# A change to a kernel

A Trainium2 kernel in raw Bass. Each change is traced through the code before it is run; then its result is given, and at the end why.

## The inputs

The reference program's inputs, by name, type and shape:

~~~text
x: float32 [2048, 256]
adj: float32 [2048, 2048]
L0_gnn_weight: float32 [256, 256]
L2_gnn_Wq: float32 [256, 256]
L2_gnn_bq: float32 [256]
L2_gnn_Wk: float32 [256, 256]
L2_gnn_bk: float32 [256]
L2_gnn_Wv: float32 [256, 256]
L2_gnn_bv: float32 [256]
L3_gnn_Wks: float32 [8, 256, 64]
L3_gnn_Wqs: float32 [8, 256, 64]
L3_gnn_Wvs: float32 [8, 256, 64]
L3_gnn_Wo: float32 [8, 64, 256]
~~~

## The kernel

This version passes the check below. Parts that the changes do not touch are left out, as marked.

~~~python
import concourse.bass as bass
from concourse import mybir
from contextlib import ExitStack
F32 = mybir.dt.float32
F32R = mybir.dt.float32r
I32 = mybir.dt.int32
ALU = mybir.AluOpType
ACT = mybir.ActivationFunctionType
AX = mybir.AxisListType
P = 128
N = 2048
D = 256
TILES = N // P
DC = D // P
BLK = 512
CHUNKS = N // BLK
SUB = BLK // P
HELD = 4
HEADS = 8
KD = 64
HK = HEADS * KD
LN_EPS = 1e-5
EDGE_EPS = 1e-12
ATT_SCALE = float(D) ** -0.5
HEAD_SCALE = float(KD) ** -0.5
IDENTITY_BIAS = 0.01
MASK_VAL = 1e16
LOWEST = -3.0e38
Z_LAG = 3
FLAG_STEPS = 10
NORMS_BOUND = (1e8 / (D * HEAD_SCALE)) ** 2
def active(t, lag, count=TILES):
    return not isinstance(t, int) or lag <= t < count + lag
def wait(eng, sem, value):
    if not isinstance(value, int) or value > 0:
        eng.wait_ge(sem, value)
def own_instruction(eng, held):
    eng.sem_inc(held, 1)
def over_tiles(eng, step, lag=0, count=TILES, peel=2, slots=2, tail=0):
    for t in range(peel):
        step(t, t % slots)
    with eng.Fori(peel // slots, (count - tail) // slots) as group:
        for s in range(slots):
            step(group * slots + s, s)
    for t in range(count - tail, count + lag):
        step(t, t % slots)
def loaded(t, s, slots=2):
    return (t - s) * (16 // slots) + 16
def tile_cols(t):
    return bass.ds(t * P, P)
def f32(ap):
    return ap.bitcast(F32)
def build(nc, x, xT, adj, adjT, adj_diag, w0, wqT, bq, wkT, bk, wvT, bv, hwk, hwq, hwv, hwvT, hwo, hwo_rows,
          ident_in, out):
    with ExitStack() as ctx:
        def sb(name, shape, dt=F32):
            return ctx.enter_context(nc.sbuf_tensor(name, shape, dt))
        def sem(name):
            return ctx.enter_context(nc.semaphore(name))
        X = sb("X", [P, TILES, D])
        XT = sb("XT", [P, DC, N])
        opA_hi = sb("opA_hi", [P, TILES, D], F32R)
        opA_lo = sb("opA_lo", [P, TILES, D], F32R)
        with nc.sbuf_tensor("opB_hi", [P, TILES, D], F32R) as opB_hi, \
                nc.sbuf_tensor("opB_lo", [P, TILES, D], F32R) as opB_lo, \
                nc.sbuf_tensor("edges", [P, CHUNKS, BLK], F32R) as edges:
            pass
        X2 = sb("X2", [P, TILES, D])
        incidences = sb("incidences", [P, 2, N])
        heads = sb("heads", [P, N])
        keyT_hi = sb("keyT_hi", [P, DC, N], F32R)
        keyT_lo = sb("keyT_lo", [P, DC, N], F32R)
        raw = sb("raw", [P, 2, N])
        part_hi = sb("part_hi", [P, CHUNKS, BLK], F32R)
        part_lo = sb("part_lo", [P, CHUNKS, BLK], F32R)
        w0_sb = sb("w0_sb", [P, DC, D])
        wqT_sb = sb("wqT_sb", [P, DC, D])
        wkT_sb = sb("wkT_sb", [P, DC, D])
        wvT_sb = sb("wvT_sb", [P, DC, D])
        bq_sb = sb("bq_sb", [P, DC])
        bk_sb = sb("bk_sb", [P, DC])
        bv_sb = sb("bv_sb", [P, D])
        stage = sb("stage", [P, 2, HK * D // P])
        wvo_sb = sb("wvo_sb", [P, DC, D])
        ident = sb("ident", [P, P])
        ident_r = sb("ident_r", [P, P], F32R)
        ones = sb("ones", [P, P])
        ones_r = sb("ones_r", [P, 1], F32R)
# ... lines 89 to 102 left out
        redge = sb("redge", [P, TILES])
# ... lines 104 to 115 left out
        xT_tile = sb("xT_tile", [P, 2, DC, P])
# ... lines 117 to 131 left out
        psum = ctx.enter_context(nc.psum_tensor("psum", [P, 8, BLK], F32))
# ... lines 133 to 142 left out
        held_columns = bank[0][:, 0:2]
        edges_flat = edges[:, :, :].rearrange("p q n -> p (q n)")
        xw_out = [bank[(v + 2) % 4][:, 0:D] for v in range(4)]
        wvo_out = [bank[3][:, c * D:(c + 1) * D] for c in range(DC)]
        totals = bank[2][0:1, 0:4]
        acc_weighted = [wide[:, s, 0:D] for s in range(2)]
        rc_out = [wide[:, 2 + s, 0:P] for s in range(2)]
        inc = [incidences[:, k, :] for k in range(2)]
        HALF = N // 2
        xT_out1 = bank[0][:, 0:D].rearrange("p (c q) -> p c q", c=DC)
        key_out = bank[1][:, 0:D].rearrange("p (c q) -> p c q", c=DC)
        value_out = bank[2][:, 0:D]
        q_out = bank[3][:, 0:D].rearrange("p (c q) -> p c q", c=DC)
        xT_out2 = bank[3][:, D:2 * D].rearrange("p (c q) -> p c q", c=DC)
        attended = bank[2][:, 0:D]
        mixed = bank[2][:, D:2 * D]
        mixed_last = wide[:, 0, 0:D]
        def mixed_of(u):
            return mixed_last if isinstance(u, int) and u >= TILES - 3 else mixed
        ident_in_sem, x_in = sem("ident_in"), [sem(f"x_in{k}") for k in range(2)]
        xT_in, w_in, stage_vo_in, stage_qk_in = (sem(n) for n in ("xT_in", "w_in", "stage_vo_in", "stage_qk_in"))
        row_in = [sem(f"row_in{s}") for s in range(4)]
        row_summed, row_counted = sem("row_summed"), sem("row_counted")
        held_lo_done, held_summed, held_row, held_column, held_taken = (
            sem(n) for n in ("held_lo", "held_summed", "held_row", "held_column", "held_taken"))
        dve_held, pe_held = sem("dve_held"), sem("pe_held")
        consts, ones_ready, ident_ready = sem("consts"), sem("ones_ready"), sem("ident_ready")
        xw_done, wvo_ps, wvo_ready = sem("xw_done"), sem("wvo_ps"), sem("wvo_ready")
        norms_done, degree_step, flag_step = sem("norms_done"), sem("degree_step"), sem("flag_step")
        deg1_done, dinv_done, rcount_done = sem("deg1_done"), sem("dinv_done"), sem("rcount_done")
        z_hi, z_lo, totals_done = sem("z_hi"), sem("z_lo"), sem("totals_done")
        def named(prefix, names):
            return {n: sem(f"{prefix}_{n}") for n in names.split()}
        L0 = named("l0", "in0 in1 hi lo chunk_used acc branch y stats mv veps rstd xn")
        L1 = named("l1", "in0 in1 rc_diag rc_ps heads inc acc y stats mv veps rstd xn rows "
                         "signs xT_ps xT xT_all key_ps key_hi key_lo value_ps value value_hi value_lo")
        L2 = named("l2", "in0 in1 q_ps qf q_hi q_lo scores masked mx nmax exp tr_ps w_hi w_lo attended "
                         "rsum y stats mv veps rstd xn rows xT_ps xT xT_all mixed "
                         "y3 stats3 mv3 veps3 rstd3 out stored0 stored1")
        G = named("l3", "weights key_ps key_hi key_lo value_ps value_hi value_lo adj_in q_ps qf q_hi q_lo "
                        "scores penalty taken masked mx exp tr_ps w_hi w_lo attended rsum head head_t_ps head_t mixed "
                        "added stats mv veps rstd normed stored0 stored1 zeroed")
        head_wq, head_wk, head_wv = (stage[:, 0, k * DC * KD:(k + 1) * DC * KD].rearrange("p (c k) -> p c k", c=DC)
                                     for k in range(3))
        head_wo = stage[0:KD, 1, 0:D]
        head_key_hi, head_key_lo = keyT_hi[0:KD, 0, :], keyT_lo[0:KD, 0, :]
        head_value_hi, head_value_lo = opA_hi[:, :, 0:KD], opA_lo[:, :, 0:KD]
        head_qf, head_q_hi, head_q_lo = qf[0:KD, 0, :], q_hi[0:KD, 0, :], q_lo[0:KD, 0, :]
        head_key_out = wide[0:KD, :, :]
        head_value_out = [bank[2 + k][:, :].rearrange("p (t k) -> p t k", t=TILES // 2) for k in range(2)]
        head_q_out = bank[3][0:KD, 0:P]
        head_attended = bank[2][:, 0:KD]
        head_padded = vf[:, 0:P]
        head_T_out, head_T = bank[3][:, 0:P], qf[:, 1, :]
        head_mixed = bank[2][:, 0:D]
        scores_sb, adj_sb = raw[:, 0, :], raw[:, 1, :]
        def needed(eng):
            eng.wait_ge(flag_step, FLAG_STEPS)
            return eng.value_load(flag_int[0:1, 0:1], min_val=0, max_val=2 * N * N + 1) >= 1
        def heads_and_tiles(eng, per_head, per_tile):
            with eng.Fori(0, HEADS) as h:
                per_head(h)
                with eng.Fori(0, TILES) as t:
                    per_tile(h * TILES + t, t)
        def operand_tiles(t, s):
            if not isinstance(t, int) or t > HELD + 2:
                return [(t - Z_LAG, (s - Z_LAG) % 4)]
            return [(v, v) for v in {HELD: (0,), HELD + 1: (1,), HELD + 2: (2, 3)}.get(t, ())]
        def next_split(t, s):
            if not isinstance(t, int) or HELD + 2 <= t < TILES:
                return [(t - HELD, s, q) for q in range(CHUNKS)]
            return [(0, 0, q) for q in range(CHUNKS)] if t == 0 else [None] * CHUNKS
        def late_split(t):
            return [(1, 1, q) for q in range(CHUNKS) if t == q + 1] if isinstance(t, int) else []
        def score_order(u):
            return (0, 2, 1, 3) if isinstance(u, int) and u == 0 else range(CHUNKS)
# ... lines 219 to 222 left out
        def _(sp):
            def rows(t, s):
                wait(sp, row_summed, t - 3)
                wait(sp, row_counted, t - 3)
                held = isinstance(t, int) and t < HELD
                sp.dma_start(row_slot[s], (adjT if held else adj)[tile_cols(t), :]).then_inc(row_in[s], 16)
            over_tiles(sp, rows, peel=4, slots=4)
            def blocks0(n, s):
                if isinstance(n, int) and n < 2:
                    sp.wait_ge(row_summed, TILES - 3 + n)
                    sp.wait_ge(row_counted, TILES - 3 + n)
                wait(sp, L0["lo"], (n - 1) * CHUNKS)
                sp.dma_start(raw[:, s, :], adjT[tile_cols(n + HELD), :]).then_inc(L0[f"in{s}"], 16)
                if isinstance(n, int) and n < 2:
                    sp.wait_ge(row_summed, TILES - 1 + n)
                    sp.wait_ge(row_counted, TILES - 1 + n)
                    half = slice(n * TILES // 2, (n + 1) * TILES // 2)
                    sp.dma_start(X[:, half, :], x[:, half, :]).then_inc(x_in[n], 16)
                if isinstance(n, int) and n == 1:
                    for dst, src in later_weights:
                        sp.dma_start(dst, src).then_inc(w_in, 16)
            over_tiles(sp, blocks0, count=TILES - HELD)
            def blocks1(t, s):
                if isinstance(t, int) and t < 2:
                    sp.wait_ge(L0["lo"], (TILES - HELD - 1 + t) * CHUNKS)
                wait(sp, L1["inc"], (t - 1) * 2)
                wait(sp, L1["signs"], t - 1)
                sp.dma_start(raw[:, s, :], adjT[tile_cols(t), :]).then_inc(L1[f"in{s}"], 16)
            over_tiles(sp, blocks1)
            def attention(t, s):
                if active(t, 4):
                    u = t - 4
                    sp.wait_ge(L2["out"], u + 1)
                    sp.dma_start(out[tile_cols(u), :], out_tile[:, s, :]).then_inc(L2[f"stored{s}"], 16)
                if active(t, 0):
                    if isinstance(t, int) and t < 2:
                        sp.wait_ge(L1["inc"], (TILES - 1 + t) * 2)
                        sp.wait_ge(L1["signs"], TILES - 1 + t)
                    wait(sp, L2["tr_ps"], (t - 1) * CHUNKS)
                    sp.dma_start(raw[:, s, :], adj[tile_cols(t), :]).then_inc(L2[f"in{s}"], 16)
            over_tiles(sp, attention, lag=4, peel=4)
            for s in range(2):
                sp.wait_ge(L2[f"stored{s}"], 16 * TILES // 2)
            with sp.If(needed(sp)):
                def weights(h):
                    sp.wait_ge(G["added"], h * TILES + 1)
                    for dst, src in ((head_wq, hwq), (head_wk, hwk), (head_wv, hwv)):
                        sp.dma_start(dst, src.rearrange("p (c h k) -> p c h k", c=DC, h=HEADS)[:, :, h, :])\
                            .then_inc(G["weights"], 16)
                    sp.dma_start(head_wo, hwo_rows[bass.ds(h * KD, KD), :]).then_inc(G["weights"], 16)
                def adjacency(n, t):
                    sp.wait_ge(G["taken"], n + 1)
                    sp.dma_start(adj_sb, adj[tile_cols(t), :]).then_inc(G["adj_in"], 16)
                heads_and_tiles(sp, weights, adjacency)
                with sp.Fori(0, TILES // 2) as pair:
                    for s in range(2):
                        sp.wait_ge(G["normed"], pair * 2 + s + 1)
                        sp.dma_start(out[tile_cols(pair * 2 + s), :], out_tile[:, s, :])\
                            .then_inc(G[f"stored{s}"], 16)
                for s in range(2):
                    sp.wait_ge(G[f"stored{s}"], 16 * TILES // 2 + 16)
        @block.gpsimd
        def _(pool):
            nc.gpsimd.memset(minus_half[:, :], -0.5).then_inc(consts, 1)
            nc.gpsimd.memset(ones[:, :], 1.0).then_inc(consts, 1)
            nc.gpsimd.memset(sums[:, :], 0.0).then_inc(consts, 1)
            nc.gpsimd.memset(ln_eps[:, :], LN_EPS).then_inc(consts, 1)
            nc.gpsimd.memset(below_one[:, :], -(1.0 - 2.0 ** -24)).then_inc(consts, 1)
            pool.wait_ge(consts, 5)
            def degree(t, s):
                one = bass.ds(t, 1)
                if isinstance(t, int) and t < HELD:
                    pool.wait_ge(held_taken, t + 1)
                else:
                    pool.wait_ge(row_summed, t + 1)
                nc.gpsimd.tensor_tensor(deg1[:, one], deg[:, one], ones[:, 0:1], ALU.add).then_inc(deg1_done, 1)
                pool.wait_ge(deg1_done, t + 1)
                nc.gpsimd.tensor_tensor(dinv[:, one], deg1[:, one], minus_half[:, 0:1], ALU.pow)\
                    .then_inc(dinv_done, 1)
            over_tiles(pool, degree, peel=HELD)
            pool.wait_ge(degree_step, 1)
            nc.gpsimd.tensor_tensor(rcount[:, :], count_safe[:, :], minus_half[:, :], ALU.pow)\
                .then_inc(rcount_done, 1)
            def norm_scale(L, t, s):
                pool.wait_ge(L["mv"], t + 1)
                nc.gpsimd.tensor_tensor(veps[:, s, :], mv[:, s, 1:2], ln_eps[:, :], ALU.add).then_inc(L["veps"], 1)
                pool.wait_ge(L["veps"], t + 1)
                nc.gpsimd.tensor_tensor(rstd[:, s, :], veps[:, s, :], minus_half[:, 0:1], ALU.pow)\
                    .then_inc(L["rstd"], 1)
            def keep_rows(L, t, s):
                pool.wait_ge(L["xn"], t + 1)
                nc.gpsimd.tensor_copy((X2 if L is L1 else X)[:, t, :], xn[:, s, :]).then_inc(L["rows"], 1)
            def step0(t, s):
                norm_scale(L0, t, s)
            over_tiles(pool, step0)
            def step1(t, s):
                norm_scale(L1, t, s)
                keep_rows(L1, t, s)
                pool.wait_ge(L1["xT"], t + 1)
                nc.gpsimd.tensor_copy(XT[:, :, tile_cols(t)], xT_tile[:, s, :, :]).then_inc(L1["xT_all"], 1)
            over_tiles(pool, step1)
            def step2(t, s):
                if active(t, 1):
                    u = t - 1
                    pool.wait_ge(L2["mv3"], u + 1)
                    nc.gpsimd.tensor_tensor(veps3[:, :], mv3[:, 1:2], ln_eps[:, :], ALU.add)\
                        .then_inc(L2["veps3"], 1)
                    pool.wait_ge(L2["veps3"], u + 1)
                    nc.gpsimd.tensor_tensor(rstd3[:, :], veps3[:, :], minus_half[:, 0:1], ALU.pow)\
                        .then_inc(L2["rstd3"], 1)
                if active(t, 0):
                    norm_scale(L2, t, s)
                    keep_rows(L2, t, s)
                if active(t, 1):
                    u = t - 1
                    pool.wait_ge(L2["xT"], u + 1)
                    nc.gpsimd.tensor_copy(XT[:, :, tile_cols(u)], xT_tile[:, 1 - s, :, :]).then_inc(L2["xT_all"], 1)
            over_tiles(pool, step2, lag=1)
            with pool.If(needed(pool)):
                with pool.Fori(0, TILES) as t:
                    pool.wait_ge(G["mv"], t + 1)
                    nc.gpsimd.tensor_tensor(veps3[:, :], mv3[:, 1:2], ln_eps[:, :], ALU.add).then_inc(G["veps"], 1)
                    pool.wait_ge(G["veps"], t + 1)
                    nc.gpsimd.tensor_tensor(rstd3[:, :], veps3[:, :], minus_half[:, 0:1], ALU.pow)\
                        .then_inc(G["rstd"], 1)
        @block.scalar
        def _(act):
# ... lines 350 to 356 left out
            def degree(t, s):
                if isinstance(t, int) and t < HELD:
                    act.wait_ge(row_in[s], loaded(t, s, 4))
                    nc.scalar.activation(held_hi[t], row_slot[s], ACT.Copy).then_inc(row_summed, 1)
                elif active(t, 0):
                    act.wait_ge(row_in[s], loaded(t, s, 4))
                    wait(act, row_summed, t)
                    nc.scalar.activation(sign_out[:, :], row_slot[s], ACT.Copy,
# ... lines 365 to 376 left out
            def head_diagonal(t, s):
                wait(act, L1["rc_ps"], t - 1)
                nc.scalar.activation(diag_rc[:, s, :], ident[:, :], ACT.Copy, scale=rcount[:, bass.ds(t, 1)])\
                    .then_inc(L1["rc_diag"], 1)
            over_tiles(act, degree, lag=Z_LAG, peel=8, slots=4)
            act.wait_ge(row_summed, TILES)
            def weight_norms():
                act.wait_ge(L1["signs"], 4)
                act.wait_ge(stage_qk_in, 32)
                for s in range(2):
                    wait(act, norms_done, s)
                    nc.scalar.activation(sign_out[:, 0:HK * DC], stage[:, s, :], ACT.Square,
                                         accum_out=sums[:, 1 + s:2 + s]).then_inc(norms_done, 1)
                act.wait_ge(norms_done, 2)
            def split_hi(L, t, s, q):
                if q == 0:
                    act.wait_ge(L[f"in{s}"], loaded(t, s))
                wait(act, L["chunk_used"], (t - 1) * CHUNKS + q + 1)
                nc.scalar.activation(part_hi[:, q, :], raw[:, s, q * BLK:(q + 1) * BLK], ACT.Copy)\
                    .then_inc(L["hi"], 1)
            def step0(t, s):
                if isinstance(t, int) and t == HELD:
                    act.wait_ge(rcount_done, 1)
                    for k in range(2):
                        head_diagonal(k, k)
                for chunk in next_split(t, s):
                    if chunk:
                        split_hi(L0, *chunk)
                if isinstance(t, int) and 1 <= t <= HELD:
                    u = t - 1
                    act.wait_ge(L0["acc"], u + 1)
                    wait(act, L0["y"], u)
                    nc.scalar.activation(branch[:, :], held_acc[u], ACT.Relu, scale=dinv[:, u:u + 1])\
                        .then_inc(L0["branch"], 1)
                for chunk in late_split(t):
                    split_hi(L0, *chunk)
                if isinstance(t, int) and t == 1:
                    act.wait_ge(wvo_ready, DC)
                    for k, src in ((0, hwq), (1, hwk)):
                        act.dma_start(stage[:, k, :], src).then_inc(stage_qk_in, 16)
            over_tiles(act, step0, lag=2, peel=HELD + 2)
            act.wait_ge(w_in, 16 * len(later_weights))
            def queries_hi(t):
                act.wait_ge(L2["qf"], DC * (t + 1))
                wait(act, L2["scores"], t * CHUNKS)
                nc.scalar.activation(q_hi[:, :, :], qf[:, :, :], ACT.Copy).then_inc(L2["q_hi"], 1)
            def step1(t, s):
                for q in range(CHUNKS):
                    if q == 1 and isinstance(t, int) and t == TILES + 1:
                        queries_hi(0)
                    if q == 0 and active(t, 3):
                        w = t - 3
                        act.wait_ge(L1["xT_ps"], w + 1)
                        wait(act, L1["value_ps"], w - 1)
                        wait(act, L1["xT_all"], w - 1)
                        nc.scalar.activation(xT_tile[:, 1 - s, :, :], xT_out1, ACT.Copy).then_inc(L1["xT"], 1)
                    if q == 1 and active(t, 0):
                        act.wait_ge(L1[f"in{s}"], loaded(t, s))
                        wait(act, L1["signs"], t)
                        nc.scalar.activation(sign_out[:, :], raw[:, s, :], ACT.Sign, bias=below_one[:, :],
                                             accum_out=signs[:, bass.ds(t, 1)]).then_inc(L1["signs"], 1)
                    if q == 1 and active(t, 0, TILES - 2):
                        head_diagonal(t + 2, s)
                    if q == 2 and active(t, 3):
                        w = t - 3
                        act.wait_ge(L1["key_ps"], w + 1)
                        for c in range(DC):
                            nc.scalar.activation(keyT_hi[:, c, tile_cols(w)], key_out[:, c, :], ACT.Identity,
                                                 bias=bk_sb[:, c:c + 1]).then_inc(L1["key_hi"], 1)
                        act.wait_ge(L1["value"], w + 1)
                        nc.scalar.activation(opA_hi[:, w, :], vf[:, :], ACT.Copy).then_inc(L1["value_hi"], 1)
                if isinstance(t, int) and t == 3:
                    weight_norms()
            over_tiles(act, step1, lag=3, peel=4, tail=2)
            def weights_hi(u, q):
                act.wait_ge(L2["tr_ps"], u * CHUNKS + q + 1)
                wait(act, L2["attended"], (u - 1) * CHUNKS + q + 1)
                nc.scalar.activation(part_hi[:, q, :], bank[q % 2][:, :], ACT.Copy).then_inc(L2["w_hi"], 1)
            def step2(t, s):
                if active(t, 2):
                    weights_hi(t - 2, 0)
                    weights_hi(t - 2, 1)
                if isinstance(t, int) and t == 1:
                    queries_hi(1)
                if active(t, 1):
                    u = t - 1
                    act.wait_ge(L2["nmax"], u + 1)
                    wait(act, L2["rsum"], u - 1)
                    nc.scalar.activation(raw[:, 1 - s, :], raw[:, 1 - s, :], ACT.Exp, bias=nmax[:, 1 - s, :],
                                         accum_out=wsum[:, 1 - s, :]).then_inc(L2["exp"], 1)
                if active(t, 0) and not (isinstance(t, int) and t < 2):
                    queries_hi(t)
                if active(t, 2):
                    weights_hi(t - 2, 2)
                if active(t, 3):
                    u = t - 3
                    act.wait_ge(L2["xT_ps"], u + 1)
                    wait(act, L2["mixed"], u - 1)
                    wait(act, L2["xT_all"], u - 1)
                    act.wait_ge(L2["qf"], DC * (t + 1) if active(t, 0) else DC * TILES)
                    nc.scalar.activation(xT_tile[:, 1 - s, :, :], xT_out2, ACT.Copy).then_inc(L2["xT"], 1)
                if active(t, 2):
                    weights_hi(t - 2, 3)
            over_tiles(act, step2, lag=3, peel=4)
            with act.If(needed(act)):
                def head_operands(h):
                    act.wait_ge(G["key_ps"], h + 1)
                    nc.scalar.activation(head_key_hi, head_key_out, ACT.Copy).then_inc(G["key_hi"], 1)
                    act.wait_ge(G["value_ps"], h + 1)
                    for k in range(2):
                        nc.scalar.activation(head_value_hi[:, k * TILES // 2:(k + 1) * TILES // 2, :],
                                             head_value_out[k], ACT.Copy).then_inc(G["value_hi"], 1)
# ... lines 489 to 501 left out
        def _(dve):
            def held_to_row(r):
                dve.wait_ge(held_summed, r + 1)
                nc.vector.tensor_reduce(out=held_rows, in_=held_rows_out.rearrange("p w (k i) -> p w i k", i=P),
                                        axis=AX.X, op=ALU.add).then_inc(held_row, 1)
            def held_to_columns(r):
                dve.wait_ge(held_column, r + 1)
                nc.vector.tensor_copy(deg_count[:, :, r], held_columns).then_inc(held_taken, 1)
            def degree(t, s):
# ... lines 511 to 517 left out
                elif active(t, 0):
                    dve.wait_ge(row_in[s], loaded(t, s, 4))
                    wait(dve, row_counted, t)
                    nc.vector.tensor_scalar(part_lo[:, :, :].rearrange("p q n -> p (q n)"), row_slot[s], 0.0, 0.0,
# ... lines 522 to 534 left out
            nc.vector.tensor_scalar(count_safe[:, :], count[:, :], EDGE_EPS ** 2, None, ALU.max)\
                .then_inc(degree_step, 1)
            def split_lo(L, t, s, q):
                dve.wait_ge(L["hi"], t * CHUNKS + q + 1)
                nc.vector.tensor_tensor(part_lo[:, q, :], raw[:, s, q * BLK:(q + 1) * BLK], f32(part_hi[:, q, :]),
                                        ALU.subtract).then_inc(L["lo"], 1)
            def statistics(L, u, b):
                dve.wait_ge(L["y"], u + 1)
                nc.vector.bn_stats(stats[:, b, :], ysum[:, b, :]).then_inc(L["stats"], 1)
                dve.wait_ge(L["stats"], u + 1)
                wait(dve, L["rstd"], u - 1)
                own_instruction(dve, dve_held)
                nc.vector.bn_aggr(mv[:, b, :], stats[:, b, :]).then_inc(L["mv"], 1)
            def norm(L, u, b):
                dve.wait_ge(L["rstd"], u + 1)
                if L is not L0:
                    wait(dve, L["rows"], u - 1)
                normed = X[:, u, :] if L is L0 else xn[:, b, :]
                nc.vector.tensor_scalar(normed, ysum[:, b, :], mv[:, b, 0:1], rstd[:, b, :],
                                        ALU.subtract, ALU.mult).then_inc(L["xn"], 1)
            def incidence(t, s, k):
                cols = slice(k * HALF, (k + 1) * HALF)
                part = raw[:, s, cols]
                if k == 0:
                    dve.wait_ge(L1[f"in{s}"], loaded(t, s))
                    dve.wait_ge(L1["rc_ps"], t + 1)
                nc.vector.scalar_tensor_tensor(
                    heads[:, cols].rearrange("p (j i) -> p j i", i=P), part.rearrange("p (j i) -> p j i", i=P), 0.0,
                    rc_out[s].rearrange("p (o i) -> p o i", o=1).broadcast_to([P, HALF // P, P]),
                    ALU.is_gt, ALU.mult).then_inc(L1["heads"], 1)
                dve.wait_ge(L1["heads"], t * 2 + k + 1)
                nc.vector.tensor_tensor(inc[s][:, cols], part, heads[:, cols], ALU.add).then_inc(L1["inc"], 1)
            def step0(t, s):
                for q, chunk in enumerate(next_split(t, s)):
                    if chunk:
                        split_lo(L0, *chunk)
                    if q == 1 and active(t, 2):
                        norm(L0, t - 2, s)
                if isinstance(t, int) and t == TILES:
                    incidence(0, 0, 0)
                if active(t, 1):
                    b, u = 1 - s, t - 1
                    if not (isinstance(u, int) and u < HELD):
                        dve.wait_ge(L0["acc"], u + 1)
                        wait(dve, L0["y"], u)
                        nc.vector.tensor_scalar(branch[:, :], acc_weighted[b], dinv[:, bass.ds(u, 1)], 0.0,
                                                ALU.mult, ALU.max).then_inc(L0["branch"], 1)
                    if isinstance(t, int) and t == 1:
                        dve.wait_ge(x_in[0], 16)
                    if isinstance(t, int) and t == HELD + 1:
                        dve.wait_ge(x_in[1], 16)
                    dve.wait_ge(L0["branch"], u + 1)
                    nc.vector.tensor_tensor(ysum[:, b, :], branch[:, :], X[:, u, :], ALU.add).then_inc(L0["y"], 1)
                    statistics(L0, u, b)
                for chunk in late_split(t):
                    split_lo(L0, *chunk)
                if isinstance(t, int) and t == TILES:
                    incidence(0, 0, 1)
            over_tiles(dve, step0, lag=2, peel=HELD + 2)
            dve.wait_ge(rcount_done, 1)
            nc.vector.tensor_tensor(head_sum[:, :], count[:, :], rcount[:, :], ALU.mult).then_inc(degree_step, 1)
            dve.wait_ge(degree_step, 2)
            nc.vector.tensor_tensor(edge_deg[:, :], head_sum[:, :], deg[:, :], ALU.add).then_inc(degree_step, 1)
            dve.wait_ge(degree_step, 3)
            nc.vector.reciprocal(redge[:, :], edge_deg[:, :]).then_inc(degree_step, 1)
            dve.wait_ge(w_in, 16 * len(later_weights))
            def full_edges():
                dve.wait_ge(L1["signs"], TILES)
                nc.vector.tensor_scalar(diag_sign[:, :], diag[:, :], 1.0 - 2.0 ** -24, None, ALU.is_gt)\
                    .then_inc(flag_step, 1)
                nc.vector.tensor_scalar(diag_least[:, :], diag[:, :], 1.0 - 2.0 ** -24, None, ALU.is_ge)\
                    .then_inc(flag_step, 1)
                dve.wait_ge(flag_step, 2)
                nc.vector.tensor_tensor(diag_sign[:, :], diag_sign[:, :], diag_least[:, :], ALU.add)\
                    .then_inc(flag_step, 1)
                dve.wait_ge(flag_step, 3)
                nc.vector.tensor_tensor(signs[:, :], signs[:, :], diag_sign[:, :], ALU.subtract).then_inc(flag_step, 1)
                dve.wait_ge(flag_step, 4)
                nc.vector.tensor_scalar(signs[:, :], signs[:, :], float(N), None, ALU.add).then_inc(flag_step, 1)
                dve.wait_ge(flag_step, 5)
                nc.vector.reduce_sum(sums[:, 0:1], signs[:, :], axis=AX.X).then_inc(flag_step, 1)
            def mask_scores(u, b, n, q):
                dve.wait_ge(L2["scores"], u * CHUNKS + n + 1)
                own_instruction(dve, dve_held)
                part = raw[:, b, q * BLK:(q + 1) * BLK]
                nc.vector.tensor_tensor_reduce(out=part, in0=wide[:, q, :], in1=part, scale=2.0,
                                               scalar=LOWEST, op0=ALU.add, op1=ALU.max,
                                               accum_out=mx[:, q:q + 1]).then_inc(L2["masked"], 1)
            def queries(t):
                dve.wait_ge(L2["q_ps"], t + 1)
                wait(dve, L2["q_hi"], t)
                wait(dve, L2["q_lo"], t)
                for c in range(DC):
                    nc.vector.tensor_scalar(qf[:, c, :], q_out[:, c, :], bq_sb[:, c:c + 1], ATT_SCALE / 2,
                                            ALU.add, ALU.mult).then_inc(L2["qf"], 1)
            def queries_lo(t):
                dve.wait_ge(L2["q_hi"], t + 1)
                nc.vector.tensor_tensor(q_lo[:, :, :], qf[:, :, :], f32(q_hi[:, :, :]), ALU.subtract)\
                    .then_inc(L2["q_lo"], 1)
            def step1(t, s):
                if isinstance(t, int) and t == TILES + 1:
                    queries(0)
                for q in range(CHUNKS):
                    if q % 2 == 1 and active(t, 0) and not (isinstance(t, int) and t == 0):
                        incidence(t, s, q // 2)
                    if q == 1 and isinstance(t, int) and t == TILES + 1:
                        queries_lo(0)
                        full_edges()
                    if q == 1 and isinstance(t, int) and t == TILES + 2:
                        dve.wait_ge(L2["in0"], 16)
                        for n, chunk in enumerate(score_order(0)[:3]):
                            mask_scores(0, 0, n, chunk)
                        queries(1)
                    if q == 0 and active(t, 2):
                        wait(dve, L1["xT_ps"], t - 3)
                        norm(L1, t - 2, s)
                    if q == 2 and active(t, 3):
                        w = t - 3
                        dve.wait_ge(L1["value_ps"], w + 1)
                        wait(dve, L1["value_hi"], w)
                        wait(dve, L1["value_lo"], w)
                        nc.vector.tensor_tensor(vf[:, :], value_out, bv_sb[:, :], ALU.add).then_inc(L1["value"], 1)
                        dve.wait_ge(L1["key_hi"], DC * w + DC)
                        for c in range(DC):
                            nc.vector.scalar_tensor_tensor(keyT_lo[:, c, tile_cols(w)], key_out[:, c, :],
                                                           bk_sb[:, c:c + 1], f32(keyT_hi[:, c, tile_cols(w)]),
                                                           ALU.add, ALU.subtract).then_inc(L1["key_lo"], 1)
                        dve.wait_ge(L1["value_hi"], w + 1)
                        nc.vector.tensor_tensor(opA_lo[:, w, :], vf[:, :], f32(opA_hi[:, w, :]), ALU.subtract)\
                            .then_inc(L1["value_lo"], 1)
                if active(t, 1):
                    b, u = 1 - s, t - 1
                    dve.wait_ge(L1["acc"], u + 1)
                    nc.vector.scalar_tensor_tensor(ysum[:, b, :], acc_weighted[b], redge[:, bass.ds(u, 1)],
                                                   X[:, u, :], ALU.mult, ALU.add).then_inc(L1["y"], 1)
                    statistics(L1, u, b)
            over_tiles(dve, step1, lag=3, peel=4)
# ... lines 672 to 683 left out
            def weights_lo(u, q):
                dve.wait_ge(L2["w_hi"], u * CHUNKS + q + 1)
                nc.vector.tensor_tensor(part_lo[:, q, :], bank[q % 2][:, :], f32(part_hi[:, q, :]),
                                        ALU.subtract).then_inc(L2["w_lo"], 1)
            def step2(t, s):
                if isinstance(t, int) and t == 2:
                    needs_general_path()
                def layer3_sum(u):
                    dve.wait_ge(L2["mixed"], u + 1)
                    nc.vector.tensor_tensor(y3[:, :], mixed_of(u), xn[:, s, :], ALU.add).then_inc(L2["y3"], 1)
                    dve.wait_ge(L2["y3"], u + 1)
                    nc.vector.bn_stats(stats3[:, :], y3[:, :]).then_inc(L2["stats3"], 1)
                    dve.wait_ge(L2["stats3"], u + 1)
                    own_instruction(dve, dve_held)
                    nc.vector.bn_aggr(mv3[:, :], stats3[:, :]).then_inc(L2["mv3"], 1)
                def layer2_sum(u, b):
                    dve.wait_ge(L2["attended"], (u + 1) * CHUNKS)
                    dve.wait_ge(L2["exp"], u + 1)
                    nc.vector.reciprocal(rsum[:, :], wsum[:, b, :]).then_inc(L2["rsum"], 1)
                    dve.wait_ge(L2["rsum"], u + 1)
                    nc.vector.scalar_tensor_tensor(ysum[:, b, :], attended, rsum[:, :], X2[:, u, :],
                                                   ALU.mult, ALU.add).then_inc(L2["y"], 1)
                last_weights = isinstance(t, int) and t == TILES + 1
                if active(t, 4) and not last_weights:
# ... lines 708 to 723 left out
                if active(t, 1):
                    b, u = 1 - s, t - 1
                    dve.wait_ge(L2[f"in{b}"], loaded(u, b))
                    wait(dve, L2["mx"], u)
                    for n, q in enumerate(score_order(u)):
# ... lines 729 to 752 left out
            with dve.If(needed(dve)):
                dve.wait_ge(L2["out"], TILES)
                dve.wait_ge(L2["xT_all"], TILES)
                dve.wait_ge(L2["stored0"], 16 * TILES // 2)
                dve.wait_ge(L2["stored1"], 16 * TILES // 2)
# ... lines 758 to 760 left out
                dve.wait_ge(G["taken"], 1)
                nc.vector.memset(mx[:, :], 0.0).then_inc(G["added"], 1)
                def head_operands(h):
                    dve.wait_ge(G["key_hi"], h + 1)
# ... lines 765 to 772 left out
                def tile(n, t):
# ... lines 774 to 780 left out
                    dve.wait_ge(G["penalty"], 2 * n + 1)
                    nc.vector.tensor_scalar(adj_sb, adj_sb, -1.0, 1.0, ALU.mult, ALU.add).then_inc(G["penalty"], 1)
                    dve.wait_ge(G["scores"], n + 1)
                    dve.wait_ge(G["penalty"], 2 * n + 2)
                    nc.vector.scalar_tensor_tensor(scores_sb, adj_sb, -MASK_VAL,
                                                   wide[:, :, :].rearrange("p q n -> p (q n)"),
                                                   ALU.mult, ALU.add).then_inc(G["taken"], 1)
                    dve.wait_ge(G["taken"], n + 2)
                    on_diagonal = scores_sb[:, tile_cols(t)]
                    nc.vector.scalar_tensor_tensor(on_diagonal, ident[:, :], IDENTITY_BIAS, on_diagonal,
                                                   ALU.mult, ALU.add).then_inc(G["masked"], 1)
                    dve.wait_ge(G["masked"], n + 1)
                    nc.vector.reduce_max(nmax[:, 1, :], scores_sb, axis=AX.X).then_inc(G["mx"], 1)
# ... lines 794 to 805 left out
                    dve.wait_ge(G["mixed"], n + 1)
                    nc.vector.tensor_tensor(X[:, t, :], X[:, t, :], head_mixed, ALU.add).then_inc(G["added"], 1)
                heads_and_tiles(dve, head_operands, tile)
                dve.wait_ge(G["added"], HEADS * TILES + 1)
                for s in range(2):
                    dve.sem_inc(G[f"stored{s}"], 16)
# ... lines 812 to 823 left out
        def _(pe):
# ... lines 825 to 837 left out
            def held_turn(r):
                pe.wait_ge(held_row, r + 1)
                for w in range(2):
                    last = nc.tensor.matmul(held_columns[:, w:w + 1], held_rows[:, w, :], ones[0:1, 0:1],
                                            start=True, stop=True)
                last.then_inc(held_column, 1)
# ... lines 844 to 883 left out
                    last = nc.tensor.matmul(held_acc[r], lo, opA_hi[:, v, :], start=False, stop=v == TILES - 1)
                    if v == TILES - 1:
                        last.then_inc(L0["acc"], 1)
            def weighted_sum(t, s, q):
                pe.wait_ge(L0["lo"], t * CHUNKS + q + 1)
                for k in range(SUB):
                    j = q * SUB + k
                    hi, lo = (part[:, q, k * P:(k + 1) * P] for part in (part_hi, part_lo))
                    nc.tensor.matmul(acc_weighted[s], hi, opA_hi[:, j, :], start=j == 0, stop=False)
                    nc.tensor.matmul(acc_weighted[s], hi, opA_lo[:, j, :], start=False, stop=False)
                    last = nc.tensor.matmul(acc_weighted[s], lo, opA_hi[:, j, :], start=False, stop=False)
                last.then_inc(L0["chunk_used"], 1)
            def head_columns(t, s):
                pe.wait_ge(L1["rc_diag"], t + 1)
                wait(pe, L1["heads"], (t - 1) * 2)
                nc.tensor.matmul(rc_out[s], ones[:, :], diag_rc[:, s, :], start=True, stop=True)\
                    .then_inc(L1["rc_ps"], 1)
            def incidence_sum(t, s, q):
                if q % 2 == 0:
                    pe.wait_ge(L1["inc"], t * 2 + q // 2 + 1)
                for k in range(SUB):
                    j = q * SUB + k
                    last = nc.tensor.matmul(acc_weighted[s], inc[s][:, j * P:(j + 1) * P], X[:, j, :],
                                            start=j == 0, stop=j == TILES - 1)
                if q == CHUNKS - 1:
                    last.then_inc(L1["acc"], 1)
            def step0(t, s):
                if isinstance(t, int) and t < HELD:
                    return
                pe.wait_ge(L0["branch"], t - HELD + 1 if isinstance(t, int) and t < HELD + 2 else t - 1)
                for q in range(CHUNKS):
                    weighted_sum(t - HELD, s, q)
                nc.tensor.matmul(acc_weighted[s], ident_r[:, :], opA_hi[:, t, :], start=False, stop=False)
                nc.tensor.matmul(acc_weighted[s], ident_r[:, :], opA_lo[:, t, :], start=False, stop=True)\
                    .then_inc(L0["acc"], 1)
                if isinstance(t, int) and t == HELD + 1:
                    for k in range(2):
                        head_columns(k, k)
            over_tiles(pe, step0, peel=HELD + 2)
            pe.wait_ge(w_in, 16 * len(later_weights))
            def queries(t):
                wait(pe, L2["qf"], DC * t)
                if active(t, 4):
                    pe.wait_ge(L2["xT"], t - 3)
                for o in range(DC):
                    for c in range(DC):
                        last = nc.tensor.matmul(q_out[:, o, :], wqT_sb[:, c, o * P:(o + 1) * P],
                                                XT[:, c, tile_cols(t)], start=c == 0, stop=c == DC - 1)
                last.then_inc(L2["q_ps"], 1)
            def scores(u, q):
                for c in range(DC):
                    keys = slice(q * BLK, (q + 1) * BLK)
                    nc.tensor.matmul(wide[:, q, :], q_hi[:, c, :], keyT_hi[:, c, keys], start=c == 0, stop=False)
                    nc.tensor.matmul(wide[:, q, :], q_hi[:, c, :], keyT_lo[:, c, keys], start=False, stop=False)
                    last = nc.tensor.matmul(wide[:, q, :], q_lo[:, c, :], keyT_hi[:, c, keys],
                                            start=False, stop=c == DC - 1)
                last.then_inc(L2["scores"], 1)
            def step1(t, s):
                if isinstance(t, int) and t == TILES + 1:
                    pe.wait_ge(L2["q_lo"], 1)
                    pe.wait_ge(L1["y"], TILES - 1)
                    pe.wait_ge(L1["key_lo"], DC * (TILES - 4))
                    scores(0, 0)
                    scores(0, 2)
                for q in range(CHUNKS):
                    if q == 1 and isinstance(t, int) and t == TILES:
                        pe.wait_ge(L1["xT_all"], 1)
                        queries(0)
                    if q == 1 and isinstance(t, int) and t == TILES + 1:
                        pe.wait_ge(L1["y"], TILES)
                        scores(0, 1)
                        pe.wait_ge(L1["xT_all"], 2)
                        queries(1)
                    if active(t, 0):
                        if q == 0:
                            if isinstance(t, int) and t < 2:
                                pe.wait_ge(L0["branch"], TILES - 1 + t)
                            wait(pe, L1["y"], t - 1)
                        if isinstance(t, int) and t == 0:
                            pe.wait_ge(L0["xn"], (q + 1) * SUB)
                        incidence_sum(t, s, q)
                        if q == CHUNKS - 1 and active(t, 0, TILES - 2):
                            head_columns(t + 2, s)
                    if q == 0 and active(t, 2):
                        v = t - 2
                        pe.wait_ge(L1["xn"], v + 1)
                        wait(pe, L1["xT"], v)
                        for c in range(DC):
                            last = nc.tensor.transpose(xT_out1[:, c, :], xn[:, s, c * P:(c + 1) * P], ident[:, :])
                        last.then_inc(L1["xT_ps"], 1)
                    if q == 2 and active(t, 2):
                        v = t - 2
                        pe.wait_ge(L1["xT"], v + 1)
                        wait(pe, L1["key_lo"], DC * v)
                        wait(pe, L1["value"], v)
                        for o in range(DC):
                            for c in range(DC):
                                last = nc.tensor.matmul(key_out[:, o, :], wkT_sb[:, c, o * P:(o + 1) * P],
                                                        xT_tile[:, s, c, :], start=c == 0, stop=c == DC - 1)
                        last.then_inc(L1["key_ps"], 1)
                        for c in range(DC):
                            last = nc.tensor.matmul(value_out, xT_tile[:, s, c, :], wvT_sb[:, c, :],
                                                    start=c == 0, stop=c == DC - 1)
                        last.then_inc(L1["value_ps"], 1)
# ... lines 988 to 990 left out
            pe.wait_ge(L1["value_lo"], TILES)
            pe.wait_ge(L1["xT_all"], TILES)
            def step2(t, s):
                if isinstance(t, int) and t == 2:
# ... lines 995 to 1006 left out
                def transpose_weights(q):
                    if q == 0:
                        pe.wait_ge(L2["exp"], v + 1)
                    wait(pe, L2["w_lo"], v * CHUNKS + q - 1)
                    for k in range(SUB):
                        j = q * SUB + k
                        last = nc.tensor.transpose(bank[q % 2][:, k * P:(k + 1) * P],
                                                   raw[:, s, j * P:(j + 1) * P], ident[:, :])
                    last.then_inc(L2["tr_ps"], 1)
# ... lines 1016 to 1032 left out
                def transpose_rows(u):
                    pe.wait_ge(L2["xn"], u + 1)
                    wait(pe, L2["xT"], u)
                    pe.wait_ge(L2["qf"], DC * t if active(t, 0) else DC * TILES)
                    for c in range(DC):
                        last = nc.tensor.transpose(xT_out2[:, c, :], xn[:, 1 - s, c * P:(c + 1) * P], ident[:, :])
                    last.then_inc(L2["xT_ps"], 1)
                def mix(u):
                    pe.wait_ge(L2["xT"], u + 1)
                    wait(pe, L2["y3"], u)
                    if mixed_of(u) is mixed:
# ... lines 1044 to 1072 left out
            with pe.If(needed(pe)):
                def head_operands(h):
                    pe.wait_ge(G["added"], h * TILES + 1)
                    pe.wait_ge(G["weights"], h * 64 + 64)
                    for q in range(CHUNKS):
# ... lines 1078 to 1089 left out
                def tile(n, t):
                    pe.wait_ge(G["added"], n + 1)
                    for c in range(DC):
                        last = nc.tensor.matmul(head_q_out, head_wq[:, c, :], XT[:, c, tile_cols(t)],
# ... lines 1094 to 1127 left out
def kernel(x, adj, L0_gnn_weight, L2_gnn_Wq, L2_gnn_bq, L2_gnn_Wk, L2_gnn_bk, L2_gnn_Wv, L2_gnn_bv,
# ... lines 1129 to 1133 left out
    def chunked(w):
        w = np.asarray(w)
        return w.reshape(-1, P, w.shape[1]).transpose(1, 0, 2)
    def heads_side_by_side(w):
        return np.asarray(w).transpose(1, 0, 2).reshape(D, HK)
    arrays = dict(
        x=x.reshape(TILES, P, D).transpose(1, 0, 2),
        xT=chunked(x.T),
# ... lines 1142 to 1158 left out
    args = {name: nc.dram_tensor(f"{name}_dram", a.shape, mybir.dt.from_np(a.dtype), kind="ExternalInput").ap()
            for name, a in arrays.items()}
    out = nc.dram_tensor("out_dram", (N, D), F32, kind="ExternalOutput").ap()
# ... lines 1162 to 1165 left out
~~~

## The check

Each version is built for the chip and then run in the instruction-level simulator with its race detector on. The run must end, and the outputs must be finite and agree with the reference within bounds. A version can fail by a data race, a semaphore race, a deadlock, NaN or inf, wrong values, a read of memory that it has not written, or a refusal by the build. The simulator fills memory that was never written with NaN and refuses most reads of bytes that still belong to an earlier tile. The race detector takes semaphore waits and drains, with what follows from them, as order. Queue order serves between TensorE's matmuls and transposes, except in the row-tile case below; on another engine it does not order a compute instruction's write after an earlier compute instruction's read, whatever the distance. It also counts as data races, when nothing orders them, two engines on one PSUM bank and 32-partition quadrant, reads included; two matmuls from different row tiles of one tiling mode into one bank and quadrant; and two Pool instructions in which different Q7 cores both read or both write the same 16 partitions, the cores being counted from each operand's start partition. A wait on an engine's compute instruction covers its earlier compute instructions. Most reads of SBUF or PSUM bytes last written under another tensor's name are refused, padding included.

## Change 1, to the kernel above

~~~diff
--- before.py
+++ after.py
@@ -62,12 +62,11 @@
         opA_hi = sb("opA_hi", [P, TILES, D], F32R)
         opA_lo = sb("opA_lo", [P, TILES, D], F32R)
         with nc.sbuf_tensor("opB_hi", [P, TILES, D], F32R) as opB_hi, \
-                nc.sbuf_tensor("opB_lo", [P, TILES, D], F32R) as opB_lo, \
-                nc.sbuf_tensor("edges", [P, CHUNKS, BLK], F32R) as edges:
+                nc.sbuf_tensor("opB_lo", [P, TILES, D], F32R) as opB_lo:
             pass
         X2 = sb("X2", [P, TILES, D])
         incidences = sb("incidences", [P, 2, N])
-        heads = sb("heads", [P, N])
+        edges = sb("edges", [P, CHUNKS, BLK], F32R)
         keyT_hi = sb("keyT_hi", [P, DC, N], F32R)
         keyT_lo = sb("keyT_lo", [P, DC, N], F32R)
         raw = sb("raw", [P, 2, N])
@@ -165,7 +164,7 @@
         row_summed, row_counted = sem("row_summed"), sem("row_counted")
         held_lo_done, held_summed, held_row, held_column, held_taken = (
             sem(n) for n in ("held_lo", "held_summed", "held_row", "held_column", "held_taken"))
-        dve_held, pe_held = sem("dve_held"), sem("pe_held")
+        dve_held, pe_held, pool_held = sem("dve_held"), sem("pe_held"), sem("pool_held")
         consts, ones_ready, ident_ready = sem("consts"), sem("ones_ready"), sem("ident_ready")
         xw_done, wvo_ps, wvo_ready = sem("xw_done"), sem("wvo_ps"), sem("wvo_ready")
         norms_done, degree_step, flag_step = sem("norms_done"), sem("degree_step"), sem("flag_step")
@@ -179,6 +178,7 @@
         L2 = named("l2", "in0 in1 q_ps qf q_hi q_lo scores masked mx nmax exp tr_ps w_hi w_lo attended "
                          "rsum y stats mv veps rstd xn rows xT_ps xT xT_all mixed "
                          "y3 stats3 mv3 veps3 rstd3 out stored0 stored1")
+        added = [[sem(f"l1_added{k}{s}") for s in range(2)] for k in range(2)]
         G = named("l3", "weights key_ps key_hi key_lo value_ps value_hi value_lo adj_in q_ps qf q_hi q_lo "
                         "scores penalty taken masked mx exp tr_ps w_hi w_lo attended rsum head head_t_ps head_t mixed "
                         "added stats mv veps rstd normed stored0 stored1 zeroed")
@@ -245,7 +245,9 @@
             def blocks1(t, s):
                 if isinstance(t, int) and t < 2:
                     sp.wait_ge(L0["lo"], (TILES - HELD - 1 + t) * CHUNKS)
-                wait(sp, L1["inc"], (t - 1) * 2)
+                if active(t, 2):
+                    for k in range(2):
+                        sp.wait_ge(added[k][s], loaded(t - 2, s))
                 wait(sp, L1["signs"], t - 1)
                 sp.dma_start(raw[:, s, :], adjT[tile_cols(t), :]).then_inc(L1[f"in{s}"], 16)
             over_tiles(sp, blocks1)
@@ -256,7 +258,8 @@
                     sp.dma_start(out[tile_cols(u), :], out_tile[:, s, :]).then_inc(L2[f"stored{s}"], 16)
                 if active(t, 0):
                     if isinstance(t, int) and t < 2:
-                        sp.wait_ge(L1["inc"], (TILES - 1 + t) * 2)
+                        for k in range(2):
+                            sp.wait_ge(added[k][t], loaded(TILES - 2 + t, t))
                         sp.wait_ge(L1["signs"], TILES - 1 + t)
                     wait(sp, L2["tr_ps"], (t - 1) * CHUNKS)
                     sp.dma_start(raw[:, s, :], adj[tile_cols(t), :]).then_inc(L2[f"in{s}"], 16)
@@ -312,15 +315,29 @@
             def keep_rows(L, t, s):
                 pool.wait_ge(L["xn"], t + 1)
                 nc.gpsimd.tensor_copy((X2 if L is L1 else X)[:, t, :], xn[:, s, :]).then_inc(L["rows"], 1)
+            def add_weights(t, s):
+                for k in range(2):
+                    cols = slice(k * HALF, (k + 1) * HALF)
+                    pool.wait_ge(L1["heads"], t * 2 + k + 1)
+                    own_instruction(pool, pool_held)
+                    pool.dma_start(inc[s][:, cols], raw[:, s, cols], accum_op=ALU.add).then_inc(added[k][s], 16)
             def step0(t, s):
+                if isinstance(t, int) and t == TILES - 1:
+                    add_weights(0, 0)
                 norm_scale(L0, t, s)
-            over_tiles(pool, step0)
+            over_tiles(pool, step0, tail=2)
             def step1(t, s):
-                norm_scale(L1, t, s)
-                keep_rows(L1, t, s)
-                pool.wait_ge(L1["xT"], t + 1)
-                nc.gpsimd.tensor_copy(XT[:, :, tile_cols(t)], xT_tile[:, s, :, :]).then_inc(L1["xT_all"], 1)
-            over_tiles(pool, step1)
+                if active(t, 2):
+                    keep_rows(L1, t - 2, s)
+                if active(t, 3):
+                    u = t - 3
+                    pool.wait_ge(L1["xT"], u + 1)
+                    nc.gpsimd.tensor_copy(XT[:, :, tile_cols(u)], xT_tile[:, 1 - s, :, :]).then_inc(L1["xT_all"], 1)
+                if active(t, 0) and not (isinstance(t, int) and t == 0):
+                    add_weights(t, s)
+                if active(t, 1):
+                    norm_scale(L1, t - 1, 1 - s)
+            over_tiles(pool, step1, lag=3, peel=4)
             def step2(t, s):
                 if active(t, 1):
                     u = t - 1
@@ -559,11 +576,9 @@
                     dve.wait_ge(L1[f"in{s}"], loaded(t, s))
                     dve.wait_ge(L1["rc_ps"], t + 1)
                 nc.vector.scalar_tensor_tensor(
-                    heads[:, cols].rearrange("p (j i) -> p j i", i=P), part.rearrange("p (j i) -> p j i", i=P), 0.0,
+                    inc[s][:, cols].rearrange("p (j i) -> p j i", i=P), part.rearrange("p (j i) -> p j i", i=P), 0.0,
                     rc_out[s].rearrange("p (o i) -> p o i", o=1).broadcast_to([P, HALF // P, P]),
                     ALU.is_gt, ALU.mult).then_inc(L1["heads"], 1)
-                dve.wait_ge(L1["heads"], t * 2 + k + 1)
-                nc.vector.tensor_tensor(inc[s][:, cols], part, heads[:, cols], ALU.add).then_inc(L1["inc"], 1)
             def step0(t, s):
                 for q, chunk in enumerate(next_split(t, s)):
                     if chunk:
@@ -900,7 +915,7 @@
                     .then_inc(L1["rc_ps"], 1)
             def incidence_sum(t, s, q):
                 if q % 2 == 0:
-                    pe.wait_ge(L1["inc"], t * 2 + q // 2 + 1)
+                    pe.wait_ge(added[q // 2][s], loaded(t, s))
                 for k in range(SUB):
                     j = q * SUB + k
                     last = nc.tensor.matmul(acc_weighted[s], inc[s][:, j * P:(j + 1) * P], X[:, j, :],
~~~

### Trace

1. The hunks in order.
   - Allocation: `edges` leaves the closed `with` and takes the place of `heads`, as F32R `[P, CHUNKS, BLK]`.
   - Semaphores: `pool_held` and four `added[k][s]` are new.
   - SP `blocks1`: the wait on `L1["inc"]` becomes waits on `added[0][s]` and `added[1][s]`.
   - SP `attention`, t = 0, 1: the same replacement.
   - Pool: `add_weights` is new, `step0` gets `tail=2`, `step1` is skewed with `lag=3, peel=4`.
   - DVE `incidence`: writes `inc[s]` directly; the self wait and the add are gone.
   - PE `incidence_sum`: waits on `added[q // 2][s]`.

2. Space. `opB_hi` and `opB_lo` are 16·256·4 = 16384 bytes each per partition, and `edges` is 4·512·4 = 8192. `X2`, `incidences` and `heads` are 16384, 16384 and 2048·4 = 8192. Replacing `heads` by `edges` leaves the sum unchanged; when the `with` closes its bytes are reused, and `edges` falls at the same offset as before. No later printed line reads `heads` as a tensor. `edges` is written and read under its own name.

3. Semaphore number. The printed names add up to about 144 before and 149 after, under the 256 per core. `L1["inc"]` stays declared, but no printed line increments or waits on it now. Whether an omitted line uses it cannot be seen.

4. Is the new DMA legal? `pool.dma_start(inc[s][:, cols], raw[:, s, cols], accum_op=ALU.add)` goes from SBUF to SBUF, F32 on both sides, `[128, 1024]`, issued from GpSimd. The Trainium skill's DMA page ties accumulating DMAs to SWDGE, which is this queue. Partition is dim 0, the last dim is contiguous, no element is named twice, and no cast takes place. A row of 1024 elements is below the CCE limit of 2048. `s` and `k` are Python integers, so the addresses are static inside the `Fori`.

5. Does the DMA read its destination and source after they are written? `pool.wait_ge(L1["heads"], t * 2 + k + 1)` is met by the DVE instruction that wrote half k of `inc[s]`. That instruction sits behind `dve.wait_ge(L1[f"in{s}"], loaded(t, s))`, so `raw[:, s]` has landed too. Both accumulator operands are then last written under `incidences` and `raw`. Halves 0 and 1 are disjoint columns, so two accumulates in flight do not meet. The same page warns that nothing protects bytes beside an accumulate; steps 6 and 7 test that.

6. May DVE overwrite `inc[s]` at tile t while tile t-2 is still in use? The removed add and the new direct write both follow `dve.wait_ge(L1["rc_ps"], t + 1)`. For t = 2 that is `rc_ps >= 3`, given by `head_columns(2, 0)`, which PE issues in step 0 after `incidence_sum(0, 0, 3)`. PE had waited there for `added[0][0] >= 16` at q = 0 and `added[1][0] >= 16` at q = 2. A wait on an engine's compute instruction covers its earlier compute instructions, so the PE reads are done, and through PE's waits both accumulates are done. The same chain serves t = 9 and t = 15. For t = 0 and 1 the write into the former `opB_lo` bytes sits behind the same `in` and `rc_ps` waits as the old add; the dropped self wait ordered only DVE with itself.

7. Does SP reload `raw[:, s]` too early? At t = 2 it waits `added[k][0] >= loaded(0, 0) = 16` for both k. The DVE read precedes each accumulate through `heads`, and `signs >= 1` covers ScalarE's read of tile 0. At t = 3: `added[k][1] >= loaded(1, 1) = 16`, `signs >= 2`. At t = 15: `loaded(13, 1)` = 12·8+16 = 112, seven DMAs in slot 1, namely tiles 1 to 13. In `attention`, t = 0 needs `loaded(14, 0)` = 128 and t = 1 `loaded(15, 1)` = 128; eight DMAs of 16 give exactly 128. The constants agree.

8. Can two DMAs share one semaphore in flight? `added[k][s]` gets +16 for t and for t+2. The DMA for t+2 waits `heads` of t+2, which waits `rc_ps >= t+3`, which PE issues after its wait on tile t's full count. One is complete before the next starts, and the two halves have separate semaphores. No partial count is ambiguous.

9. Pool loop ranges. `step0` with peel 2 and tail 2 runs 0, 1, then `Fori(1, 7)` for t = 2 to 13, then 14 and 15 as integers. `add_weights(0, 0)` thus runs once, before `norm_scale(L0, 15, 1)`. `step1` with peel 4 runs 0 to 3, `Fori(2, 8)` for 4 to 15, then 16, 17, 18. Tile 0 is excluded from `add_weights` there; tiles 1 to 15 are each added once. `norm_scale` covers t-1 = 0 to 15, `keep_rows` 0 to 15, the XT copies 0 to 15.

10. Can Pool hang at step0 t = 15? It needs `heads >= 2` before `rstd` 16. DVE at t = 16 does `norm(L0, 14)` (needs `rstd >= 15`, given at Pool t = 14), `incidence(0, 0, 0)`, then `statistics(L0, 15)` with `rstd >= 15`, then `incidence(0, 0, 1)`. Only DVE t = 17 needs `rstd >= 16`. No cycle; PE's first `added` wait is met from here.

11. Does the skewed `step1` close a cycle? Trip t = 6:
   - Pool `keep_rows(4)` needs `xn >= 5`: DVE step 6, q = 0, needing `rstd >= 5` from Pool step 5 and `rows >= 3` from Pool step 4 (tile 2 is the third).
   - XT copy 3 needs `xT >= 4`: ScalarE step 6, q = 0, needing `xT_ps >= 4` from PE step 5 and `xT_all >= 2` from Pool step 4.
   - `add_weights(6)` needs `heads` 13 and 14: DVE step 6, q = 1 and 3, with `rc_ps >= 7` from PE step 4. Between them, at q = 2, DVE needs `value_ps >= 4` from PE step 5, which needs `added` of tile 5 (Pool step 5) and `xT >= 4`.
   - `norm_scale(5)` needs `mv >= 6`: DVE's end of step 6, needing `acc >= 6` from PE step 5.

   Every need points to an earlier step or an earlier line in the same step, except PE step 5's `xT >= 4` at q = 2, which ScalarE step 6 gives at q = 0 from the `xT_ps >= 4` that PE step 5 sent at its own q = 0. At t = 1 the `heads` 3 and 4 rest on SP's `blocks1(1)` and `rc_ps >= 2`. At t = 17, `keep_rows(15)` needs `xn >= 16` from DVE step 17, q = 0, after Pool step 16 gave `rstd` 16. At t = 18 the last XT copy needs `xT >= 16` from ScalarE step 18.

12. Slots of the moved lines. `keep_rows(t-2, s)` reads `xn[:, s]`, which DVE wrote by `norm(L1, t - 2, s)`. The XT copy of t-3 reads `xT_tile[:, 1 - s]`, which ScalarE wrote for w = t-3. `norm_scale(t-1, 1-s)` matches `b = 1 - s` in DVE. All parities agree.

13. Pool reuse of `veps` and `rstd`. The write of `veps[:, s]` for u waits `mv >= u+1`, and DVE's `statistics` had waited `rstd >= u-1`, so the power of u-2 has read it. The `rstd` overwrite comes after DVE's `norm(u-2)`, earlier on DVE than the `mv` of u. Every Pool operand starts at partition 0, so cores do not cross.

14. Values. `inc` held `part + heads`; it now holds `heads` plus `raw` added by DMA, one fp32 add of the same two numbers. `pool_held` is only incremented.

15. Weighing. No fault appears in the printed lines. The riskiest access is the accumulate into `inc[s]` beside DVE's rewrite two tiles later; it is closed by `dve.wait_ge(L1["rc_ps"], t + 1)` together with PE's `pe.wait_ge(added[q // 2][s], loaded(t, s))`. What remains open is an unseen use of `heads` or `L1["inc"]`. The forecast is a pass.

Verdict before the run: it passes the check (chance of passing: 82 in 100).

### Result

The version failed with a data race.

~~~text
RaceCondition: Single-core race (core 0)
READ(redge) without proper synchronization with prior op WRITE(redge) which is DVE instruction #174, but this READ is only synchronized with DVE instructions through #173.
Prior Instruction I-1790 : DVE Reciprocal wait:S[degree_step]>=3 out=[dt.float32@redge_set:[[16, 128], [1, 16]]] in=[dt.float32@edge_deg_set:[[16, 128], [1, 16]]]  update:S[degree_step]++1
Current Instruction I-1797 : DVE TensorScalarPtr wait:S[l1_acc]>=1 out=[dt.float32@ysum_set:[[512, 128], [1, 256]]] in=[dt.float32@psum_set:[[4096, 128], [1, 256]], dt.float32@redge_set:[[16, 128], [1, 1]], dt.float32@X_set:[[4096, 128], [1, 256]]] op0=AluOpType.mult reverse0=False op1=AluOpType.add reverse1=False apply_transpose=False is_tensor_scalar_addr=False is_scalar_tensor_tensor=True is_tensor_tensor_scan=False negate_second_output=False  update:S[l1_y]++1
~~~

## Trying a fix

The DVE `scalar_tensor_tensor` of layer 1 tile 0, which waits `l1_acc >= 1`, reads `redge` with no order after `reciprocal`, DVE instruction #174; only #173 is covered, through `degree_step >= 3`. `acc` 1 reaches back to `heads` 2 and `L0["xn"]` 16, all issued before the reciprocal. In the old code `incidence(1, 1, 0)` lay between, and its self wait `dve.wait_ge(L1["heads"], t * 2 + k + 1)`, there `heads >= 3`, covered the reciprocal. Removing that line set the race off. This repair supplies a wait on the reciprocal's own increment, the fourth of `degree_step`. Directly behind the reciprocal it runs once and serves all 16 tiles, without restoring per-half waits. Other printed layer 1 reuses keep cover from `stats`, `rstd`, `value_lo` or `rc_ps`.

~~~diff
--- before.py
+++ after.py
@@ -613,4 +613,5 @@
             dve.wait_ge(degree_step, 3)
             nc.vector.reciprocal(redge[:, :], edge_deg[:, :]).then_inc(degree_step, 1)
+            dve.wait_ge(degree_step, 4)
             dve.wait_ge(w_in, 16 * len(later_weights))
             def full_edges():
~~~

The printed increments of `degree_step` are four: `count_safe`, `head_sum`, `edge_deg` and `redge`. The new wait therefore needs exactly the reciprocal and cannot block on another engine. Every later DVE read of `redge` follows it. No space or semaphore is added. What remains is a second race that this one hid, in the accumulating DMA's first reuse of a slot or at a left-out line that leaned on the removed self wait. A pass is likely. Chance of passing: 85 in 100.

The patched version passed the check.

The run confirms that the wait on the fourth `degree_step` increment closes the missing order, and that no second race was hidden in this check; the patched version was not run on a chip. The patch supplies the order that the check found missing. It waits once, on DVE's own instruction, and keeps the accumulating DMA and `edges` in the place of `heads`. No other printed place needs mending.

## Why change 1 failed

The rule that decides the case is the check's: a wait on an engine's compute instruction covers that engine's earlier compute instructions, and a read of an earlier compute result needs such a wait, direct or through another engine, or an explicit drain, on the same engine too; among compute instructions queue order serves only between TensorE's matmuls and transposes, except for two matmuls from different row tiles of one tiling mode into one bank and quadrant. Before the change, the self waits in `incidence` at t = 1 came after the reciprocal, and so covered it by chance, though they were there for `heads`.

On a chip, the Trainium skill's Vector engine page requires a semaphore for a same-engine read-after-write, but reports that one intervening DVE op removed the stale read. Two lie between here, so likely only the checker objects (not run).

The trace in hindsight. Step 6 fell short at "the dropped self wait ordered only DVE with itself". The words are true, but they were treated as harmless, without asking which other DVE results the wait had covered. Listing DVE from `degree_step` to the first `ysum` of `step1` shows it: `reciprocal` increments to 4, no printed line of the failing version waits for 4, and only `w_in`, `in1`, `rc_ps` and `acc` waits stand between it and `redge[:, bass.ds(u, 1)]`. None of those waits rests on the reciprocal. Later reads are covered by `dve.wait_ge(L["stats"], u + 1)` in `statistics`, so only the first one is exposed. The patched version waits before it.

Step 10 also misstates a count: `statistics(L0, 15)` waits `rstd` at u - 1 = 14, not 15. Its conclusion that no cycle arises is not affected. Step 15 named the accumulate into `inc` as the riskiest access; the message is about another buffer. Its "No fault appears in the printed lines" was false: the reciprocal, the read and the waits between them are all printed.

To carry over. When a change deletes an engine's wait on its own semaphore, list every earlier result of that engine which the wait covered, and find for each the order that now precedes its first read after that place. Do the same for bytes that its earlier instructions read or wrote and a later one writes over. Between TensorE's matmuls and transposes queue order serves, except for two matmuls from different row tiles of one tiling mode into one bank and quadrant.
